# A change to a kernel

A Trainium2 kernel in raw Bass. Each change is traced through the code before it is run; then its result is given, and at the end why.

## The inputs

From the reference program:

~~~python
kernel_name = 'mk_adaln_d2_jaxref_r8_f3e6c4'
~~~

The reference program's inputs, by name, type and shape:

~~~text
L0_attn_x: float32 [1, 2048, 256]
L0_attn_Wq: float32 [256, 256]
L0_attn_Wk: float32 [256, 16]
L0_attn_Wv: float32 [256, 16]
L0_attn_Wo: float32 [256, 256]
L0_attn_bo: float32 [256]
L0_ffn_gate_weight: float32 [8, 256]
L0_ffn_wi: float32 [8, 256, 1024]
L0_ffn_wo: float32 [8, 1024, 256]
L0_c: float32 [1, 256]
L0_wmod: float32 [256, 1536]
L1_attn_W_in: float32 [256, 768]
L1_attn_b_in: float32 [768]
L1_attn_W_out: float32 [256, 256]
L1_attn_b_out: float32 [256]
L1_attn_gamma: float32 [256]
L1_attn_beta: float32 [256]
L1_ffn_gate_w: float32 [8, 256]
L1_ffn_w1: float32 [8, 512, 256]
L1_ffn_w2: float32 [8, 256, 512]
L1_ffn_w3: float32 [8, 512, 256]
L1_c: float32 [1, 256]
L1_wmod: float32 [256, 1536]
~~~

## The kernel

This version passes the check below. Parts that the changes do not touch are left out, as marked.

~~~python
import concourse.bass as bass
from concourse import mybir
from contextlib import ExitStack
FP = mybir.dt.float32
BF = mybir.dt.bfloat16
U32 = mybir.dt.uint32
ALU = mybir.AluOpType
ACT = mybir.ActivationFunctionType
AX = mybir.AxisListType
P = 128
T = 2048
D = 256
NT = T // P
KH = D // P
H, HD = 16, 16
GH = 4
NG = H // GH
QC = 512
NC = T // QC
TQ = QC // P
MODS = 6
SA, CA, GA, SB, CB, GB = range(MODS)
# ... lines 23 to 31 left out
KROWS = PROD * HD
BROW = KROWS
# ... lines 34 to 39 left out
def last_bcast(ap, n):
    return ap.unsqueeze(2).to_broadcast([ap.shape[0], ap.shape[1], n])
def stepper(eng, sem, count):
    def step(ins):
        count[0] += 1
        ins.then_inc(sem, 1)
        eng.wait_ge(sem, count[0])
    return step
def quarter(ap, q):
    return ap[:, TQ * q:TQ * (q + 1), :]
# ... lines 50 to 52 left out
        last = nc.vector.bn_stats(k.stats[:, i, :], k.x[:, i, :])
    step(last)
    for i in tiles:
        last = nc.vector.bn_aggr(k.mv[:, i, :], k.stats[:, i, :])
# ... lines 57 to 61 left out
    last = nc.vector.bn_stats(k.stats[:, i, :], k.x[:, i, :])
# ... lines 63 to 73 left out
def ln_apply(nc, dve, step, k, q, scale, shift, rstd_ready, h_ready):
# ... lines 75 to 77 left out
        last = nc.vector.tensor_scalar(k.h[:, i, :], k.x[:, i, :], k.mv[:, i, 0:1], k.rstd[:, i:i + 1],
                                       ALU.subtract, ALU.mult)
# ... lines 80 to 82 left out
    nc.vector.tensor_tensor(hq, hq, bcast(shift, TQ), ALU.add).then_inc(h_ready, 1)
# ... lines 84 to 92 left out
        last = nc.scalar.activation(k.h[:, i, :], k.x[:, i, :], ACT.Identity, bias=k.nbias[:, i:i + 1],
                                    scale=k.rstd[:, i:i + 1])
    last.then_inc(norm_ready, 1)
def ln_modulate(nc, dve, step, k, q, scale, shift, norm_ready, h_ready):
# ... lines 97 to 99 left out
    nc.vector.tensor_tensor(hq, hq, bcast(shift, TQ), ALU.add).then_inc(h_ready, 1)
def transpose_quarter(nc, k, src, q, banks):
    out = []
    for half in range(KH):
        for i in range(TQ):
            last = nc.tensor.transpose(banks[half][:, P * i:P * (i + 1)],
# ... lines 106 to 114 stand in the diff
PAIRED = NC
ORDER = ([(c, 0) for c in range(NC)] + [(NC - 1, g) for g in range(1, NG)]
         + [(c, g) for c in range(NC - 2, -1, -1) for g in range(1, NG)])
def front_schedule():
    groups = list(ORDER)
    units = [(s, kt) for s, (c, g) in enumerate(groups) for kt in range(TQ * (c + 1))]
# ... lines 121 to 130 left out
    NU = len(units)
# ... lines 132 to 142 left out
    extras = {u: [] for u in range(NU + 1)}
    for s, (c, g) in enumerate(groups):
        if (c, g) == [t for t in groups if t[0] == c][-1]:
            first = min(start[s] + TQ * (c + 1) + 2, NU - len(order) + 1) if c else NU
            for n, (kind, t) in enumerate(order):
                extras[min(first + n, NU)].append((kind, TQ * c + t))
    entries = []
    pre, n = [], 0
    for c in range(NC):
        for count in EARLY.get(c, ()):
# ... lines 153 to 165 stand in the diff
            first_use.setdefault(ch[4][0], min(u for u in range(NU) if issued[u] > n))
    per_unit, halves, k = [], [], 0
    for u in range(NU + 1):
        mine = [("P", n) for n in range(ready[u], ready[u + 1])] if u < NU else []
        first = len(entries)
        entries += mine + extras[u]
# ... lines 172 to 179 left out
    return groups, units, chunks, pairs, halves, start, upto, entries, len(pre), per_unit
def phase_front(nc, k, a, sem, sb):
    groups, units, chunks, pairs, halves, start, upto, entries, NPRE, per_unit = front_schedule()
    at = {e: r for r, e in enumerate(entries)}
    place = {e: h for h, e in enumerate(halves)}
    last_of = {c: max(s for s, (cc, g) in enumerate(groups) if cc == c) for c in range(NC)}
# ... lines 186 to 192 stand in the diff
        ring = [ctx.enter_context(nc.psum_tensor(f"f_r{s}", [P, QC], FP)) for s in range(RING)]
        ot = ctx.enter_context(nc.psum_tensor("f_o", [P, QC], FP))
        pj = [sc[1][:, 0, :], sc[1][:, 1, :], ot[:, :]]
        wq, wo = sb("wq", [P, KH, D]), sb("wo", [P, KH, D])
# ... lines 197 to 209 stand in the diff
        prob = sb("prob", [P, 2, GH, QC])
        mpart = sb("mpart", [P, 2, GH, TQ, NC])
        mneg, m2, m2t = sb("mneg", [P, GH, TQ]), sb("m2", [P, 2, GH, TQ], BF), sb("m2t", [P, NS, 32], BF)
        causal, unread = sb("causal", [P, QC]), sb("unread", [P, RING, QC], BF)
# ... lines 214 to 228 stand in the diff
        wqd_ready = sem("f_wqd_ready")
        silu_done, col_done, col_ready, wk_ready = sem("f_silu_done"), sem("f_col_done"), sem("f_col_ready"), sem("f_wk_ready")
        var1_ready, rstd1_ready, xh_ready = sem("f_var1_ready"), sem("f_rstd1_ready"), sem("f_xh_ready")
        tp_done, hT_ready, pj_done, part_done = sem("f_tp_done"), sem("f_hT_ready"), sem("f_pj_done"), sem("f_part_done")
        spilled = [sem(f"f_spilled{n}") for n in range(3)]
        q_in = [sem(f"f_q_in{c}") for c in range(NC)]
        q_rest = sem("f_q_rest")
        ring_done, ring_used = sem("f_ring_done"), [sem(f"f_ring_used{b}") for b in range(RING)]
        gates_ready, wo_ready, bias_added = sem("f_gates_ready"), sem("f_wo_ready"), sem("f_bias_added")
        s_done, e_done, masked = sem("f_s_done"), sem("f_e_done"), sem("f_masked")
        pv_done, o_copied = sem("f_pv_done"), sem("f_o_copied")
        rows_ready, rows_in = sem("f_rows_ready"), [sem(f"f_rows_in{s}") for s in range(NS)]
        zero_set, zeroed, marks_set, marked = sem("f_zero_set"), sem("f_zeroed"), sem("f_marks_set"), sem("f_marked")
        var2_ready, rstd2_ready = sem("f_var2_ready"), sem("f_rstd2_ready")
        block = ctx.enter_context(nc.Block())
        def bank(r):
            return ring[r % RING]
        def uses(r):
            return r // RING + 1
        @block.tensor
        def _(pe):
            def free(r):
                if r >= RING:
                    pe.wait_ge(ring_used[r % RING], uses(r) - 1)
            def turn(c):
                pe.wait_ge(xh_ready, c + 1)
                if c:
                    pe.wait_ge(hT_ready, 2 * c)
# ... lines 257 to 261 left out
            def project(c, j):
                pe.wait_ge(hT_ready, 2 * c + 2)
# ... lines 264 to 269 left out
            def take_away(c, step, j):
                pe.wait_ge(part_done, 9 * c + 3 * step + j + 1)
                piece = ks[:, QC * c:QC * (c + 1)] if j == 2 else parts[:, c % 2, step, j, :]
                nc.tensor.matmul(pj[j], minus[:, 1 + step if j == 2 else 0, :], piece, start=False, stop=True,
                                 skip_group_check=True).then_inc(pj_done, 1)
            def vals(r, c):
                free(r)
                pe.wait_ge(hT_ready, 2 * c + 2)
                for i in range(TQ):
                    for t in range(KH):
                        last = nc.tensor.matmul(bank(r)[:, HD * i:HD * (i + 1)], hT[:, c % 2, t, P * i:P * (i + 1)],
                                                wv[:, t, :], start=(t == 0), stop=(t == KH - 1))
# ... lines 282 to 292 stand in the diff
                c, g = groups[s]
                pe.wait_ge(part_done, 9 * (c + 1))
                pe.wait_ge(q_in[c], 16 * QLOADS)
                if c == 0 and g:
                    pe.wait_ge(q_rest, 16 * QLOADS)
            def maxima_product(dst, s, hs, qt, ck, w):
# ... lines 299 to 308 left out
            def first_pass(r, n):
# ... lines 310 to 316 left out
                maxima_product(bank(r)[:, 0:w], s, hs, qt, ck, w).then_inc(ring_done, 1)
            def out_turn(r, i):
# ... lines 319 to 322 left out
                last.then_inc(ring_done, 1)
            def norm_turn(r, i):
                free(r)
                ra = at[("A", i)]
                pe.wait_ge(ring_used[ra % RING], uses(ra))
                for t in range(KH):
                    last = nc.tensor.transpose(bank(r)[:, P * t:P * (t + 1)], on[:, i % 2, P * t:P * (t + 1)], k.ident[:, :])
                last.then_inc(ring_done, 1)
            def out_project(r, i):
                free(r)
                rb = at[("B", i)]
                pe.wait_ge(ring_used[rb % RING], uses(rb))
# ... lines 335 to 338 left out
                last.then_inc(ring_done, 1)
# ... lines 340 to 355 left out
            def values(u):
# ... lines 357 to 365 left out
                for j in range(GH):
                    last = nc.tensor.matmul(ot[32 * j:32 * (j + 1), off:QC], vaug[:, kt, :],
                                            prob[:, u % 2, j, off:QC], start=(kt == 0), stop=(kt == TQ * (c + 1) - 1),
                                            tile_position=(0, 32 * j))
                last.then_inc(pv_done, 1)
            pe.wait_ge(silu_done, 1)
            pe.wait_ge(wmod_in[0], 16)
            for m in range(2):
# ... lines 374 to 381 stand in the diff
            pe.wait_ge(wq_in, 16 * 3)
            pe.wait_ge(wk_ready, 1)
# ... lines 384 to 407 left out
            for u, (s, kt) in enumerate(units):
                mine, more, copies = per_unit[u]
                if kt == 0:
                    pe.wait_ge(rows_in[s], 16 * NROWDMA)
# ... lines 412 to 421 left out
            values(NU - 1)
            for r in per_unit[NU][1]:
                entry(r)
# ... lines 425 to 436 stand in the diff
                for half in range(KH):
                    act.wait_ge(tp_done, 2 * c + half + 1)
                    nc.scalar.activation(hT[:, c % 2, half, :], sc[0][:, half, :], ACT.Identity,
                                         bias=modcol[:, 0, half:half + 1], scale=modcol[:, 1, half:half + 1]).then_inc(hT_ready, 1)
            def piece(c, step, j):
                act.wait_ge(pj_done, 9 * c + 3 * step + j + 1)
                if j == 2:
                    nc.scalar.activation(ks[:, QC * c:QC * (c + 1)], pj[2], ACT.Identity, bias=kpart[:, 3:4],
                                         scale=kpart[:, 0:1]).then_inc(part_done, 1)
                else:
                    if c >= 2:
# ... lines 448 to 457 stand in the diff
                               bank(r)[:, 0:D]).then_inc(ring_used[r % RING], 1)
            def entry(r):
                kind, n = entries[r]
                if kind == "M":
# ... lines 462 to 464 left out
            def copy_out(s):
# ... lines 466 to 468 left out
                nc.scalar.copy(oT[c][:, g, :], ot[:, :]).then_inc(o_copied, 1)
# ... lines 470 to 504 left out
        def _(dve):
            step = stepper(dve, k.dve_step, k.dve_steps)
            def stats(c):
                dve.wait_ge(x_in[c], 16)
# ... lines 509 to 516 left out
                                                   ALU.subtract, ALU.mult)
                last.then_inc(xh_ready, 1)
            def copy_v(r, c):
# ... lines 520 to 537 stand in the diff
                t = qt % TQ
                w = (t + 1) * P if ck == c else QC
                dve.wait_ge(ring_done, r + 1)
                if ck == c:
                    nc.vector.tensor_tensor_reduce(unread[:, r % RING, 0:w], bank(r)[:, 0:w], causal[:, QC - w:QC], 1.0, NEG,
                                                   ALU.add, ALU.max, mpart[:, s % 2, hs, t, ck:ck + 1]).then_inc(ring_used[r % RING], 1)
                else:
                    nc.vector.reduce_max(mpart[:, s % 2, hs, t, ck:ck + 1], bank(r)[:, 0:w], AX.X).then_inc(ring_used[r % RING], 1)
                if n + 1 == upto[s]:
                    for m in range(max(0, r - RING + 1), r + 1):
                        dve.wait_ge(ring_used[m % RING], uses(m))
# ... lines 549 to 552 left out
                    nc.vector.transpose(m2t[:, s, :], m2[:, :, :, :].rearrange("p s h t -> p (s h t)")).then_inc(rows_ready, 1)
            def normalise(r, i):
                dve.wait_ge(ring_done, r + 1)
                heads = bank(r)[:, :].rearrange("p (h d) -> p h d", d=32)
                step(nc.vector.reciprocal(inv[:, i % 2, :], heads[:, :, HD]))
                nc.vector.tensor_tensor(on[:, i % 2, :].rearrange("p (h d) -> p h d", d=HD), heads[:, :, 0:HD],
                                        last_bcast(inv[:, i % 2, :], HD), ALU.mult).then_inc(ring_used[r % RING], 1)
            def add_out(r, i):
                dve.wait_ge(ring_done, r + 1)
                dve.wait_ge(bias_added, i // TQ + 1)
                nc.vector.tensor_tensor(k.x[:, i, :], k.x[:, i, :], bank(r)[:, 0:D], ALU.add).then_inc(ring_used[r % RING], 1)
                dve.wait_ge(ring_used[r % RING], uses(r))
# ... lines 565 to 587 left out
            normal(2)
            normal(3)
            dve.wait_ge(causal_set, 2)
# ... lines 591 to 598 stand in the diff
                entry(r)
            dve.wait_ge(rstd2_ready, NC)
        @block.sync
        def _(sp):
# ... lines 603 to 617 stand in the diff
                    sp.dma_start(k.q_dram[c, part, :, :].rearrange("(t p) n -> p t n", p=P),
                                 parts[:, c % 2, part, :, :]).then_inc(spilled[part], 16)
            def load_queries(c, h0, h1, landed):
                for part in range(3):
                    sp.wait_ge(spilled[part], 16 * (c + 1))
                src = k.q_dram[c, :, :, :].rearrange("s (d h) n -> (s d) (h n)", d=HD)[:, QC * h0:QC * h1]
                dst = qs[:, c, :, :].rearrange("r h n -> r (h n)")[:, QC * h0:QC * h1]
                for row, count in ((0, 3 * HD), (3 * HD, 3 * HD), (6 * HD, HD)):
                    sp.dma_start(dst[row:row + count, :], src[0:count, :]).then_inc(landed, 16)
            def rows(s):
# ... lines 628 to 653 stand in the diff
                    with nc.allow_non_contiguous_dma(reason="7680 numbers, off the critical path"):
                        for n in range(3):
                            sp.dma_start(side[:, :, n, 0], marks[:, n, :].bitcast(FP)).then_inc(marked, 16)
            sp.wait_ge(marked, 16 * 3)
        @block.gpsimd
        def _(pool):
# ... lines 660 to 677 left out
            pool.wait_ge(causal_set, 1)
            nc.gpsimd.affine_select(out=causal[:, QC - P:QC], in_=causal[:, QC - P:QC], compare_op=ALU.is_ge, fill=NEG,
                                    base=0, pattern=[[-1, P]], channel_multiplier=1).then_inc(causal_set, 1)
# ... lines 681 to 693 stand in the diff
                pool.wait_ge(xh_ready, NC)
                for t in range(KH):
                    nc.gpsimd.tensor_tensor(wo[:, t, :], wo[:, t, :], k.mod[:, 0, GA, :], ALU.mult).then_inc(wo_ready, 1)
                nc.gpsimd.tensor_tensor(bo[:, :], bo[:, :], k.mod[:, 0, GA, :], ALU.mult).then_inc(done, 1)
                pool.wait_ge(done, 1)
            def add_bias(c):
                nc.gpsimd.tensor_tensor(quarter(k.x, c), quarter(k.x, c), bcast(bo[:, :], TQ), ALU.add).then_inc(bias_added, 1)
# ... lines 701 to 708 left out
            for u, (s, kt) in enumerate(units):
                if u == 12:
# ... lines 711 to 716 stand in the diff
                    off = (kt - TQ * groups[s][0]) * P
                    for pair in range(2):
                        pool.wait_ge(e_done, place[("E", u, pair)] + 1)
                        block_ = prob[:, u % 2, 2 * pair:2 * pair + 2, off:off + P]
                        nc.gpsimd.affine_select(out=block_, in_=block_, compare_op=ALU.is_ge, fill=0.0, base=0,
# ... lines 722 to 729 left out
def load_mix(sp, k, a):
    def load(dst, src):
        sp.dma_start(dst, src).then_inc(k.mix_in, 16)
# ... lines 733 to 737 left out
    for dst, src in ((k.gamma, a.L1_attn_gamma), (k.beta, a.L1_attn_beta), (k.bq, a.L1_attn_b_in[0:D])):
        sp.dma_start(dst[:, :], src.rearrange("(t p) -> p t", p=P),
                     allow_slow_non_contiguous=True).then_inc(k.mix_in, 16)
def phase_router(nc, k, a, sem, layer, gate_w):
    ctx = ExitStack()
    L = f"r{layer}_"
    with ctx:
        def sb(name, shape, dt=FP):
            return ctx.enter_context(nc.sbuf_tensor(L + name, shape, dt))
        rows = Named()
        rows.x, rows.mv, rows.rstd, rows.nbias, rows.h = k.x, k.mv, k.rstd, k.nbias, k.h
        if layer == 0:
            hx = sb("hx", [P, NT, DW])
            rows.h = hx[:, :, 0:D]
# ... lines 752 to 757 stand in the diff
        ptot = ctx.enter_context(nc.psum_tensor(L + "ptot", [P, NT, E], FP))
        gT = sb("gT", [P, KH, E])
        hT = sb("hT", [P, 2, KH, QC]) if layer == 0 else k.hT1[:, :].rearrange("p (s t n) -> p s t n", s=2, t=KH)
        plT = ctx.enter_context(nc.psum_tensor(L + "plT", [P, QC], FP))
        lT = sb("lT", [P, 2, QC])
        logits = sb("logits", [P, NT, E])
        top = sb("top", [P, NT, 8])
# ... lines 765 to 784 left out
        if layer == 1:
# ... lines 786 to 796 left out
            kept_x = sem(L + "kept_x")
# ... lines 798 to 800 left out
            inv_ready = sem(L + "inv_ready")
            inv_done = sem(L + "inv_done")
            raw = sb("raw", [P, 2, 3, 1024])
            raw_in = [sem(f"{L}raw_in{s}") for s in range(2)]
            w_done = sem(L + "w_done")
            w_copied = sem(L + "w_copied")
        bias_ready = sem(L + "bias_ready")
        norm_ready = sem(L + "norm_ready")
        h_ready = sem(L + "h_ready")
        gate_in = sem(L + "gate_in")
        tp_done = sem(L + "tp_done")
        hT_ready = sem(L + "hT_ready")
        lT_done = sem(L + "lT_done")
        lT_ready = sem(L + "lT_ready")
        log_done = sem(L + "log_done")
        delta_ready = sem(L + "delta_ready")
        exp_done = sem(L + "exp_done")
        chosen_ready = sem(L + "chosen_ready")
        rank_done = sem(L + "rank_done")
        iota_ready = sem(L + "iota_ready")
        if layer == 0:
            slots_ready = sem(L + "slots_ready")
        sent = sem(L + "sent")
        block = ctx.enter_context(nc.Block())
        KSEL = layer + 1
        @block.sync
        def _(sp):
            with nc.allow_non_contiguous_dma(reason="2048 numbers, off the critical path"):
# ... lines 829 to 834 stand in the diff
                for e in range(2):
                    load_weights0(sp, k, a, e, e)
                load_mix(sp, k, a)
                sp.wait_ge(kept_x, 16 * NC)
            else:
# ... lines 840 to 848 left out
                xv = k.sum1[0:T, :].rearrange("(i p) d -> p i d", p=P)
                for q in range(NC):
                    sp.dma_start(xv[:, TQ * q:TQ * (q + 1), :], quarter(k.x, q)).then_inc(kept_x, 16)
# ... lines 852 to 854 left out
        def _(pe):
# ... lines 856 to 871 left out
            def logit(q):
                pe.wait_ge(hT_ready, 2 * q + 2)
# ... lines 874 to 886 left out
            for q in range(NC):
                pe.wait_ge(h_ready, q + 1)
                if q >= 2:
                    pe.wait_ge(hT_ready, 2 * (q - 1))
# ... lines 891 to 898 left out
                if layer == 1 and q == 1:
                    pe.wait_ge(hT_ready, 2 * (q + 1))
# ... lines 901 to 903 left out
            turn_logit(NC - 1)
            if layer == 1:
# ... lines 906 to 911 stand in the diff
            nc.tensor.matmul(ptot[:, :, :].rearrange("p i e -> p (i e)"), k.ones_bf[:, :], rhs,
                             start=True, stop=True).then_inc(rank_done, 1)
            if layer == 1:
# ... lines 915 to 927 left out
        def _(act):
            def copy_weights(e):
                for m in range(3):
                    act.wait_ge(w_done, 3 * e + m + 1)
                    for half in range(2):
                        nc.scalar.copy(k.w1T[:, e, m, 512 * half:512 * (half + 1)],
                                       tp[(3 * e + m) % 2][half][:, :]).then_inc(w_copied, 1)
            ln_normal(nc, act, rows, 0, bias_ready, norm_ready)
            ln_normal(nc, act, rows, 1, bias_ready, norm_ready)
            def copy_logit(q):
# ... lines 938 to 940 left out
                nc.scalar.copy(lT[0:E, q % 2, :], plT[0:E, :]).then_inc(lT_ready, 1)
            for q in range(NC):
                if q >= 2:
                    act.wait_ge(lT_done, q - 1)
                for half in range(KH):
                    act.wait_ge(tp_done, 2 * q + half + 1)
                    nc.scalar.copy(hT[:, q % 2, half, :], tp[q % 2][half][:, :]).then_inc(hT_ready, 1)
# ... lines 948 to 954 left out
            if layer == 1:
                copy_weights(1)
                copy_weights(2)
# ... lines 958 to 963 stand in the diff
        @block.vector
        def _(dve):
            step = stepper(dve, k.dve_step, k.dve_steps)
            tt, ts = nc.vector.tensor_tensor, nc.vector.tensor_scalar
# ... lines 968 to 975 left out
            dve.wait_ge(iota_ready, 3 if layer == 0 else 6)
# ... lines 977 to 1009 left out
            if layer == 0:
# ... lines 1011 to 1015 left out
                step(tt(tmp[2][:, :, :], rank[:, :, :], bcast(blk[0][:, :], NT), ALU.add))
                step(tt(tmp[2][:, :, :], tmp[2][:, :, :], one_hot[0][:, :, :], ALU.mult))
                step(nc.vector.reduce_sum(small[1][:, :], tmp[2][:, :, :], AX.X))
                step(ts(small[2][:, :], tok[:, :], float(E * CAP), None, ALU.add))
                step(tt(small[3][:, :], small[1][:, :], small[2][:, :], ALU.subtract))
# ... lines 1021 to 1026 stand in the diff
                step(ts(cnt_i[:, :], cnt_i[:, :], 7, None, ALU.arith_shift_right))
                step(nc.vector.tensor_copy(blk[0][:, :], cnt_i[:, :]))
                step(nc.vector.tensor_tensor_scan(blk[1][:, :], cont[:, 0:1, 1:E + 1].rearrange(flat), blk[0][:, :], 0.0,
                                                  ALU.mult, ALU.add))
# ... lines 1031 to 1045 left out
                dve.sem_inc(inv_ready, 1)
# ... lines 1047 to 1088 left out
        def _(pool):
# ... lines 1090 to 1114 left out
            else:
                rows = k.h_rows.rearrange("(i p) d -> p i d", p=P)
                for q in range(NC):
                    pool.wait_ge(h_ready, q + 1)
                    pool.dma_start(rows[:, TQ * q:TQ * (q + 1), :], quarter(k.h, q)).then_inc(sent, 16)
                pool.wait_ge(sent, 16 * NC)
def phase_experts0(nc, k, a, sem):
    NI = F0 // P
    RT = [(0, P), (P, P), (2 * P, CAP - 2 * P)]
    ctx = ExitStack()
    with ctx:
# ... lines 1126 to 1215 left out
        def _(act):
            act.sem_inc(gelu_done, 2)
            with act.Fori(0, E // 2) as i:
                for s in range(2):
# ... lines 1220 to 1222 left out
                    nc.scalar.copy(rowsT[:, s, 1, :], pt[1][:, :]).then_inc(rowsT_ready, 1)
# ... lines 1224 to 1227 left out
        def _(dve):
            dve.sem_inc(o_copied, 2)
# ... lines 1230 to 1244 left out
            for t in range(KH):
                rn = RT[2][1]
                nc.vector.tensor_copy(gb2[rn * t:rn * (t + 1), :],
                                      k.mod[rn * t:rn * (t + 1), 0, GB, P * t:P * (t + 1)]).then_inc(gb_ready, 1)
# ... lines 1249 to 1253 left out
        def _(pool):
            for e in range(E):
                s = e % 2
                for r, (r0, rn) in enumerate(RT):
                    pool.wait_ge(o_copied, e * 3 + r + 1 + 2)
                    if rn == P:
                        nc.gpsimd.indirect_dma_start(
                            out=k.sum0, out_offset=bass.IndirectOffsetOnAxis(ap=rows[:, s, r, D:D + 1].bitcast(U32), axis=0),
                            in_=outr[:, s, r, :], in_offset=None, compute_op=ALU.add).then_inc(stored[s], 16)
                    else:
                        nc.gpsimd.indirect_dma_start(
                            out=halves, out_offset=bass.IndirectOffsetOnAxis(ap=side[:, s, 0:1].bitcast(U32), axis=0),
                            in_=outr[:, s, r, 0:P], in_offset=None, compute_op=ALU.add).then_inc(stored[s], 16)
            for s in range(2):
                pool.wait_ge(stored[s], 16 * STORES * (E // 2))
def phase_mix(nc, k, a, sem):
    ctx = ExitStack()
    with ctx:
        def sb(name, shape, dt=FP):
            return ctx.enter_context(nc.sbuf_tensor("m_" + name, shape, dt))
# ... lines 1274 to 1276 left out
        tp = [ps(f"tp{t}", [P, QC]) for t in range(KH)]
# ... lines 1278 to 1308 left out
        x_in = [sem(f"m_x_in{q}") for q in range(NC)]
# ... lines 1310 to 1330 left out
        def _(sp):
            xv = k.sum0[0:T, :].rearrange("(i p) d -> p i d", p=P)
            for q in range(NC):
                sp.dma_start(quarter(k.x, q), xv[:, TQ * q:TQ * (q + 1), :]).then_inc(x_in[q], 16)
        @block.gpsimd
        def _(pool):
# ... lines 1337 to 1357 left out
            def add_gated(q):
# ... lines 1359 to 1362 left out
                nc.gpsimd.tensor_tensor(quarter(k.x, q), quarter(k.x, q), quarter(k.h, q), ALU.add).then_inc(hb_ready, 1)
# ... lines 1364 to 1385 left out
        def _(dve):
# ... lines 1387 to 1420 left out
            gate = k.mod[:, 1, GA, :]
# ... lines 1422 to 1488 left out
        def _(act):
# ... lines 1490 to 1493 left out
            def turned(q):
                for half in range(KH):
                    act.wait_ge(tp_done, 2 * q + half + 1)
                    nc.scalar.activation(xnT[:, half, QC * q:QC * (q + 1)], tp[half][:, :], ACT.Identity,
                                         bias=k.beta[:, half:half + 1], scale=k.gamma[:, half:half + 1]).then_inc(xnT_ready, 1)
# ... lines 1499 to 1511 left out
            nc.scalar.copy(wqT[:, :, :].rearrange("p t n -> p (t n)"), pwc[:, :]).then_inc(wqT_ready, 1)
# ... lines 1513 to 1601 left out
def phase_experts1(nc, k, a, sem, out):
    FT = F1 // P
    ctx = ExitStack()
    with ctx:
# ... lines 1606 to 1608 left out
        py = [ctx.enter_context(nc.psum_tensor(f"e1_y{s}", [P, D], FP)) for s in range(2)]
# ... lines 1610 to 1624 left out
        x_in = [sem(f"e1_x_in{s}") for s in range(2)]
# ... lines 1626 to 1638 left out
        def _(pe):
            def expert_of(b):
                return pe.value_load(k.block_expert[0:1, bass.ds(b, 1)], min_val=0, max_val=E - 1)
            def transpose_rows(i, s):
                b = 2 * i + s
                pe.wait_ge(x_in[s], i * 16 + 16)
# ... lines 1645 to 1697 left out
        def _(act):
            def rows(i, s):
                b = 2 * i + s
                act.wait_ge(t_done, b + 1)
                nc.scalar.copy(xT[:, s, :, :], px[:, :, :]).then_inc(xT_ready, 1)
            def silu(i, s, peeled):
# ... lines 1704 to 1707 left out
                nc.scalar.activation(g[:, s, :], pg[s][:, :], ACT.Silu).then_inc(silu_ready, 1)
            def gate_weights(i, s):
                e = act.value_load(k.block_expert[0:1, bass.ds(2 * i + s, 1)], min_val=0, max_val=E - 1)
                nc.scalar.copy(wg[:, s, :], k.w1T[:, e, 0, :]).then_inc(wg_ready, 1)
# ... lines 1712 to 1729 left out
        def _(dve):
            def gate(b):
# ... lines 1732 to 1752 left out
            nc.vector.tensor_tensor(w_part[:, :], w_part[:, :], pw[:, 1, :], ALU.add).then_inc(w_step, 1)
            dve.wait_ge(w_step, 2)
            nc.vector.tensor_tensor(w_row[:, :], w_part[:, :], pw[:, 0, :], ALU.add).then_inc(w_step, 1)
# ... lines 1756 to 1774 left out
        def _(pool):
            def gather(b, s, peeled=False):
                if not peeled:
                    pool.wait_ge(t_done, b - 1)
                nc.gpsimd.indirect_dma_start(
                    out=xb[:, s, :], out_offset=None, in_=k.h_rows,
                    in_offset=bass.IndirectOffsetOnAxis(ap=k.tok_of[:, b:b + 1], axis=0)).then_inc(x_in[s], 16)
            def scatter(b, s):
# ... lines 1783 to 1785 left out
                nc.gpsimd.indirect_dma_start(
                    out=k.sum1, out_offset=bass.IndirectOffsetOnAxis(ap=k.row_of[:, b:b + 1], axis=0),
                    in_=y[:, s, :], in_offset=None, compute_op=ALU.add).then_inc(stored[s], 16)
# ... lines 1789 to 1797 left out
    a.L0_attn_x = aps["L0_attn_x"]
# ... lines 1799 to 1807 left out
    a.L0_wmod = aps["L0_wmod"]
# ... lines 1809 to 1819 left out
    a.L1_wmod = aps["L1_wmod"]
# ... lines 1821 to 1823 left out
def build(nc, a, out, upto=99):
    ctx = ExitStack()
    with ctx:
        def sem(name):
            return ctx.enter_context(nc.semaphore(name))
        early = []
        def early_sem(name):
            early.append(nc.alloc_semaphore(name=name))
            return early[-1]
        def sbuf(stack, name, shape, dt=FP):
            return stack.enter_context(nc.sbuf_tensor("k_" + name, shape, dt))
        k = Named()
        k.disp = nc.dram_tensor("disp0", [E * CAP + T, DW], FP).ap()
        k.sum0 = nc.dram_tensor("sum0", [T + E * CAP, D], FP).ap()
# ... lines 1838 to 1841 left out
        k.sum1 = nc.dram_tensor("sum1", [T + BLK, D], FP).ap()
        k.tok_of = sbuf(ctx, "tok_of", [P, NB], U32)
        k.row_of = sbuf(ctx, "row_of", [P, NB], U32)
        k.x = sbuf(ctx, "x", [P, NT, D])
        k.h = sbuf(ctx, "h", [P, NT, D])
        k.mod = sbuf(ctx, "mod", [P, 2, MODS, D])
        k.mv = sbuf(ctx, "mv", [P, NT, 2])
        k.var = sbuf(ctx, "var", [P, NT])
        k.rstd = sbuf(ctx, "rstd", [P, NT])
        k.mhalf = sbuf(ctx, "mhalf", [P, NT])
        k.weight = sbuf(ctx, "weight", [P, 2, NT])
        k.block_expert = sbuf(ctx, "block_expert", [P, NB], U32)
        k.ident = sbuf(ctx, "ident", [P, P])
        k.ident_bf = sbuf(ctx, "ident_bf", [P, P], BF)
        k.maskq = sbuf(ctx, "maskq", [P, P], BF)
        k.before = sbuf(ctx, "before", [P, P], BF)
# ... lines 1858 to 1860 left out
        with ExitStack() as attn:
            phase_front(nc, k, a, early_sem, lambda name, shape, dt=FP: sbuf(attn, name, shape, dt))
# ... lines 1863 to 1900 left out
    for g, part in enumerate((0, 0, 0, 1, 1, 1, 2)):
# ... lines 1902 to 1932 left out
~~~

## The check

Each version is built for the chip and then run in the instruction-level simulator with its race detector on. The run must end, and the outputs must be finite and agree with the reference within bounds. A version can fail by a data race, a semaphore race, a deadlock, NaN or inf, wrong values, a read of memory that it has not written, or a refusal by the build. The simulator fills memory that was never written with NaN and refuses most reads of bytes that still belong to an earlier tile.

## Change 1, to the kernel above

~~~diff
--- before.py
+++ after.py
@@ -106,9 +106,11 @@
                                        src[:, TQ * q + i, P * half:P * (half + 1)], k.ident[:, :])
         out.append(last)
     return out
-PRE = 44
-EARLY = {2: (2, 2, 2, 1, 1, 1, 1, 1, 1), 3: (3, 3, 3, 2, 2, 2, 2, 2, 2)}
+PRE = 45
+EARLY = {2: (2,) * 9, 3: (3,) * 9}
 MARGIN = 4
+GATE_AT = 8
+MOD_ORDER = [GA, SB, CB, GB]
 RING = 3
 QLOADS = 3
 COPIES = 3
@@ -153,13 +155,10 @@
             pre += [("P", n + j) for j in range(count)]
             n += count
         pre.append(("V", c))
-    for m in range(PRE - n):
-        pre.append(("P", n + m))
-        if m % 2 == 0 and m // 2 < 6:
-            pre.append(("M", m // 2))
-    assert ("M", 5) in pre
-    for e in pre:
-        entries.append(e)
+    assert n == PRE
+    entries += pre
+    for n, m in enumerate(MOD_ORDER):
+        extras[1 + n].append(("M", m))
     first_use = {}
     for n, ch in enumerate(chunks):
         if ch[4]:
@@ -186,7 +185,7 @@
     NU, NS = len(units), len(groups)
     diags = {u: n for n, u in enumerate(u for u, (s, kt) in enumerate(units) if kt >= TQ * groups[s][0])}
     last_unit = {start[s + 1] - 1 if s + 1 < NS else NU - 1: s for s in range(NS)}
-    NROWDMA = 8
+    NROWDMA = 4
     ctx = ExitStack()
     with ctx:
         sc = [ctx.enter_context(nc.psum_tensor(f"f_s{s}", [P, 2, QC], FP)) for s in range(2)]
@@ -197,13 +196,14 @@
         wqd = sb("wq_by_d", [P, KH, D])
         wk1, wk, wv = sb("wk1", [P, KH, HD]), sb("wk_rep", [P, KH, P]), sb("wv", [P, KH, HD])
         bo, kpart = sb("bo", [P, D]), sb("kpart", [P, 4])
-        c_col, silu_c = sb("c_col", [P, 2, KH]), sb("silu_c", [P, 2, KH, P])
-        wmod = sb("wmod", [P, 2, KH, MODS * D])
+        c_col, silu_c = sb("c_col", [P, 2, KH]), sb("silu_c", [P, KH, P])
+        wmod = sb("wmod", [P, KH, MODS * D])
         modcol = sb("modcol", [P, 2, KH])
-        gate_mag, gate_sgn = sb("gate_mag", [P, 2, D]), sb("gate_sgn", [P, 2, D])
+        gate_mag, gate_sgn = sb("gate_mag", [P, D]), sb("gate_sgn", [P, D])
         xh = k.h[:, 0:2 * TQ, :].rearrange("p (s i) d -> p s i d", s=2)
         hT = k.h[:, 2 * TQ:4 * TQ, :].rearrange("p i d -> p (i d)").rearrange("p (s t n) -> p s t n", s=2, t=KH)
-        parts = sb("q_parts", [P, 2, 3, KH, QC], BF)
+        room = sb("room", [P, 3 * KH * QC])
+        parts = room[:, :].bitcast(BF).rearrange("p (c s t n) -> p c s t n", c=2, s=3, t=KH)
         ks, vaug = sb("ks", [P, T], BF), sb("vaug", [P, NT, 32])
         qs = sb("qs", [P, NC, H, QC], BF)
         minus = sb("minus", [P, 3, P], BF)
@@ -214,15 +214,15 @@
         kept = k.h[:, :, :].rearrange("p i d -> p (i d)").rearrange("p (s g n) -> p s g n", s=2, g=NG)
         own = sb("oT", [P, 2, NG, QC])
         oT = [own[:, 0], own[:, 1], kept[:, 0], kept[:, 1]]
-        spare = wmod[:, 0, :, :].rearrange("p t n -> p (t n)")
+        spare = wmod[:, :, :].rearrange("p t n -> p (t n)")
         inv = sb("inv_sum", [P, 2, H])
         on = spare[:, 0:2 * D].rearrange("p (s d) -> p s d", s=2)
         onT = spare[:, 2 * D:4 * D].rearrange("p (s t n) -> p s t n", s=2, t=KH)
         ZW = E * CAP // P * DW // 2
-        zeros = wmod[:, 1, :, :].rearrange("p t n -> p (t n)")[:, 0:ZW]
+        zeros = room[:, 0:ZW]
         marks = sb("marks", [P, 3, E * CAP // P], U32)
         x_in = [sem(f"f_x_in{c}") for c in range(NC)]
-        c_in, wmod_in = sem("f_c_in"), [sem(f"f_wmod_in{n}") for n in range(3)]
+        c_in, wmod_in = sem("f_c_in"), [sem(f"f_wmod_in{n}") for n in range(2)]
         wq_in, const_in, wo_in = sem("f_wq_in"), sem("f_const_in"), sem("f_wo_in")
         half_set, ident_set, minus_set, causal_set = sem("f_half_set"), sem("f_ident_set"), sem("f_minus_set"), sem("f_causal_set")
         pool_step = sem("f_pool_step")
@@ -282,11 +282,9 @@
                 last.then_inc(ring_done, 1)
             def mod_rows(r, n):
                 free(r)
-                layer, piece = divmod(n, 3)
-                pe.wait_ge(wmod_in[1 + layer], 16)
+                pe.wait_ge(wmod_in[1], 16)
                 for t in range(KH):
-                    last = nc.tensor.matmul(bank(r)[:, :], silu_c[:, layer, t, :],
-                                            wmod[:, layer, t, 512 * piece:512 * (piece + 1)],
+                    last = nc.tensor.matmul(bank(r)[:, 0:D], silu_c[:, t, :], wmod[:, t, D * n:D * (n + 1)],
                                             start=(t == 0), stop=(t == KH - 1))
                 last.then_inc(ring_done, 1)
             def queries(s):
@@ -374,8 +372,8 @@
                 for half in range(KH):
                     for t in range(KH):
                         last = nc.tensor.matmul(ot[:, 2 * m + half:2 * m + half + 1],
-                                                wmod[:, 0, t, D * m + P * half:D * m + P * (half + 1)],
-                                                silu_c[:, 0, t, 0:1], start=(t == 0), stop=(t == KH - 1))
+                                                wmod[:, t, D * m + P * half:D * m + P * (half + 1)],
+                                                silu_c[:, t, 0:1], start=(t == 0), stop=(t == KH - 1))
             last.then_inc(col_done, 1)
             pe.wait_ge(ident_set, 1)
             turn(0)
@@ -425,12 +423,10 @@
         @block.scalar
         def _(act):
             xv = a.L0_attn_x[0, :, :].rearrange("(i p) d -> p i d", p=P)
-            for c in range(NC):
-                act.dma_start(quarter(k.x, c), xv[:, TQ * c:TQ * (c + 1), :]).then_inc(x_in[c], 16)
+            act.dma_start(quarter(k.x, 0), xv[:, 0:TQ, :]).then_inc(x_in[0], 16)
             act.wait_ge(c_in, 16 * 2)
-            nc.scalar.activation(silu_c[:, :, :, :].rearrange("p l t n -> p (l t) n"),
-                                 last_bcast(c_col[:, :, :].rearrange("p l t -> p (l t)"), P),
-                                 ACT.Silu).then_inc(silu_done, 1)
+            for layer, dst in enumerate((silu_c[:, :, :], k.mod[:, 1, GB, :].rearrange("p (t n) -> p t n", t=KH))):
+                nc.scalar.activation(dst, last_bcast(c_col[:, layer, :], P), ACT.Silu).then_inc(silu_done, 1)
             def copy_turned(c):
                 if c >= 2:
                     act.wait_ge(ring_done, at[("V", c - 2)] + 1)
@@ -448,10 +444,8 @@
                         act.wait_ge(spilled[step], 16 * (c - 1))
                     nc.scalar.copy(parts[:, c % 2, step, j, :], pj[j]).then_inc(part_done, 1)
             def copy_mod(r, n):
-                layer, third = divmod(n, 3)
                 act.wait_ge(ring_done, r + 1)
-                nc.scalar.copy(k.mod[:, layer, :, :].rearrange("p m d -> p (m d)")[:, 512 * third:512 * (third + 1)],
-                               bank(r)[:, :]).then_inc(ring_used[r % RING], 1)
+                nc.scalar.copy(k.mod[:, 0, n, :], bank(r)[:, 0:D]).then_inc(ring_used[r % RING], 1)
             def copy_norm(r, i):
                 act.wait_ge(ring_done, r + 1)
                 nc.scalar.copy(onT[:, i % 2, :, :].rearrange("p t n -> p (t n)"),
@@ -520,18 +514,19 @@
                 dve.wait_ge(ring_done, r + 1)
                 nc.vector.tensor_copy(vaug[:, TQ * c:TQ * (c + 1), 0:HD],
                                       bank(r)[:, 0:TQ * HD].rearrange("p (i d) -> p i d", d=HD)).then_inc(ring_used[r % RING], 1)
-            def gates(layer):
-                for n in range(3):
-                    r = at[("M", 3 * layer + n)]
-                    dve.wait_ge(ring_used[r % RING], uses(r))
-                m = k.mod[:, layer, :, :].rearrange("p (b m) d -> p b m d", b=2)
-                step(nc.vector.tensor_scalar_add(m[:, :, 1, :], m[:, :, 1, :], 1.0))
-                gate = m[:, :, 2, :]
-                step(nc.vector.tensor_scalar(gate_sgn[:, :, :], gate, 0.0, 2.0, ALU.is_ge, ALU.mult))
-                step(nc.vector.scalar_tensor_tensor(gate_mag[:, :, :], gate, -1.0, gate, ALU.mult, ALU.max))
-                step(nc.vector.tensor_scalar_max(gate_mag[:, :, :], gate_mag[:, :, :], 0.25))
-                step(nc.vector.scalar_tensor_tensor(gate, gate_sgn[:, :, :], -1.0, gate_mag[:, :, :], ALU.add, ALU.mult))
-                dve.sem_inc(gates_ready, 1)
+            def have(m):
+                r = at[("M", m)]
+                dve.wait_ge(ring_used[r % RING], uses(r))
+            def gate_row(m):
+                have(m)
+                gate = k.mod[:, 0, m, :]
+                step(nc.vector.tensor_scalar(gate_sgn[:, :], gate, 0.0, 2.0, ALU.is_ge, ALU.mult))
+                step(nc.vector.scalar_tensor_tensor(gate_mag[:, :], gate, -1.0, gate, ALU.mult, ALU.max))
+                step(nc.vector.tensor_scalar_max(gate_mag[:, :], gate_mag[:, :], 0.25))
+                step(nc.vector.scalar_tensor_tensor(gate, gate_sgn[:, :], -1.0, gate_mag[:, :], ALU.add, ALU.mult))
+            def scale_row(m):
+                have(m)
+                step(nc.vector.tensor_scalar_add(k.mod[:, 0, m, :], k.mod[:, 0, m, :], 1.0))
             def maxima(r, n):
                 s, hs, qt, ck, mate = chunks[n]
                 c, g = groups[s]
@@ -591,8 +586,12 @@
             for r in range(NPRE):
                 entry(r)
             for u in range(NU):
-                if u in (2, 4):
-                    gates(u // 2 - 1)
+                if u == GATE_AT:
+                    gate_row(GA)
+                    dve.sem_inc(gates_ready, 1)
+                if u == NU - 6:
+                    scale_row(CB)
+                    gate_row(GB)
                 for r in per_unit[u][0] + per_unit[u][1]:
                     entry(r)
             for r in per_unit[NU][1]:
@@ -603,15 +602,17 @@
             for layer, col in enumerate((a.L0_c, a.L1_c)):
                 sp.dma_start(c_col[:, layer, :], col.rearrange("a (t p) -> p (a t)", p=P),
                              allow_slow_non_contiguous=True).then_inc(c_in, 16)
-            wm = [w.rearrange("(t p) n -> p t n", p=P) for w in (a.L0_wmod, a.L1_wmod)]
-            sp.dma_start(wmod[:, 0, :, 0:512], wm[0][:, :, 0:512]).then_inc(wmod_in[0], 16)
+            wm = a.L0_wmod.rearrange("(t p) n -> p t n", p=P)
+            xv = a.L0_attn_x[0, :, :].rearrange("(i p) d -> p i d", p=P)
+            sp.dma_start(wmod[:, :, 0:2 * D], wm[:, :, 0:2 * D]).then_inc(wmod_in[0], 16)
             for w, dst in ((a.L0_attn_Wq, wq), (a.L0_attn_Wk, wk1), (a.L0_attn_Wv, wv)):
                 sp.dma_start(dst[:, :, :], w.rearrange("(t p) n -> p t n", p=P)).then_inc(wq_in, 16)
             sp.dma_start(kpart[:, :], a.kpart).then_inc(const_in, 16)
             sp.dma_start(bo[:, :], a.L0_attn_bo.partition_broadcast(P)).then_inc(const_in, 16)
+            for c in range(1, NC):
+                sp.dma_start(quarter(k.x, c), xv[:, TQ * c:TQ * (c + 1), :]).then_inc(x_in[c], 16)
+            sp.dma_start(wmod[:, :, 2 * D:MODS * D], wm[:, :, 2 * D:MODS * D]).then_inc(wmod_in[1], 16)
             sp.dma_start(wo[:, :, :], a.L0_attn_Wo.rearrange("(t p) n -> p t n", p=P)).then_inc(wo_in, 16)
-            sp.dma_start(wmod[:, 0, :, 512:MODS * D], wm[0][:, :, 512:MODS * D]).then_inc(wmod_in[1], 16)
-            sp.dma_start(wmod[:, 1, :, :], wm[1]).then_inc(wmod_in[2], 16)
             def spill(c):
                 for part in range(3):
                     sp.wait_ge(part_done, 9 * c + 3 * part + 2)
@@ -628,26 +629,24 @@
                 c, g = groups[s]
                 sp.wait_ge(rows_ready, s + 1)
                 for b in range(4):
-                    for part in range(2):
-                        dst = qs[BROW + part:BROW + part + 1, c, GH * g:GH * (g + 1), :]\
-                            .rearrange("o h (t b r) -> o (h t) b r", b=4, r=32)[:, :, b, :]
-                        sp.dma_start(dst, m2t[32 * b + NT * part:32 * b + NT * (part + 1), s, :]).then_inc(rows_in[s], 16)
+                    dst = qs[BROW:BROW + 2, c, GH * g:GH * (g + 1), :].rearrange("o h (t b r) -> o (h t) b r", b=4, r=32)[:, :, b, :]
+                    sp.dma_start(dst, m2t[32 * b:32 * (b + 1), s, :]).then_inc(rows_in[s], 16)
             spill(0)
             load_queries(0, 0, GH, q_in[0])
             load_queries(0, GH, H, q_rest)
             for c in range(1, NC):
                 spill(c)
+                load_queries(c, 0, H, q_in[c])
                 if c >= 2:
                     rows(c - 2)
-                load_queries(c, 0, H, q_in[c])
             for s in range(2, NS):
                 rows(s)
-                if s == 2:
+                if s == 8:
                     sp.wait_ge(zero_set, 1)
                     flat = k.disp[0:E * CAP, :].rearrange("(p r) d -> p (r d)", p=P)
                     for half in range(2):
                         sp.dma_start(flat[:, ZW * half:ZW * (half + 1)], zeros[:, :]).then_inc(zeroed, 16)
-                if s == 6:
+                if s == 12:
                     sp.wait_ge(zeroed, 16 * 2)
                     sp.wait_ge(marks_set, 3)
                     side = k.disp[0:E * CAP, D:DW].rearrange("(p r) (n two) -> p r n two", p=P, two=2)
@@ -681,13 +680,15 @@
             pool.wait_ge(pool_step, 3)
             nc.gpsimd.affine_select(out=k.before[:, :], in_=k.ones_bf[:, :], compare_op=ALU.is_gt, fill=0.0,
                                     base=0, pattern=[[1, P]], channel_multiplier=-1)
-            pool.wait_ge(ring_done, at[("M", 5)] + 1)
-            nc.gpsimd.memset(zeros[:, :], 0.0).then_inc(zero_set, 1)
             per = E * CAP // P
             for n, (base, each) in enumerate(((T, 1), (2 * T, 2), (2 * T + 1, 2))):
                 nc.gpsimd.iota(marks[:, n, :], pattern=[[each, per]], base=base,
                                channel_multiplier=each * per).then_inc(marks_set, 1)
             done = sem("f_bias_step")
+            def clear():
+                for part in range(3):
+                    pool.wait_ge(spilled[part], 16 * NC)
+                nc.gpsimd.memset(zeros[:, :], 0.0).then_inc(zero_set, 1)
             def fold_gate():
                 pool.wait_ge(gates_ready, 1)
                 pool.wait_ge(wo_in, 16)
@@ -711,6 +712,8 @@
                     fold_gate()
                 if u in range(13, 17):
                     add_bias(u - 13)
+                if u == 24:
+                    clear()
                 if u in rstd_after:
                     rstd2(rstd_after[u])
                 if u in diags:
@@ -752,6 +755,9 @@
             side = hx[:, :, D:DW].rearrange("p i (n two) -> p i n two", two=2)
             side_set = sem(L + "side_set")
             kept_x = sem(L + "kept_x")
+            wmod = sb("wmod", [P, KH, MODS * D])
+            gate_mag, gate_sgn = sb("gate_mag", [P, 2, D]), sb("gate_sgn", [P, 2, D])
+            wmod_in, rows_done, mod_ready = sem(L + "wmod_in"), sem(L + "rows_done"), sem(L + "mod_ready")
         tp = [[ctx.enter_context(nc.psum_tensor(f"{L}tp{s}{t}", [P, QC], FP)) for t in range(KH)] for s in range(2)]
         plog = ctx.enter_context(nc.psum_tensor(L + "plog", [P, NT, E], FP))
         prank = ctx.enter_context(nc.psum_tensor(L + "prank", [P, NT, E], FP))
@@ -829,6 +835,7 @@
                 for t in range(KH):
                     sp.dma_start(gT[:, t, :], gate_w[:, P * t:P * (t + 1)].rearrange("e p -> p e")).then_inc(gate_in, 16)
             if layer == 0:
+                sp.dma_start(wmod[:, :, :], a.L1_wmod.rearrange("(t p) n -> p t n", p=P)).then_inc(wmod_in, 16)
                 xv = k.sum0[0:T, :].rearrange("(i p) d -> p i d", p=P)
                 for q in range(NC):
                     sp.dma_start(xv[:, TQ * q:TQ * (q + 1), :], quarter(k.x, q)).then_inc(kept_x, 16)
@@ -906,6 +913,14 @@
                 pe.wait_ge(hT_ready, 2 * NC)
                 turn_weights(1)
                 turn_weights(2)
+            if layer == 0:
+                pe.wait_ge(wmod_in, 16)
+                pe.wait_ge(hT_ready, 2 * NC)
+                for n in range(3):
+                    for t in range(KH):
+                        last = nc.tensor.matmul(tp[n // 2][n % 2][:, :], k.mod[:, 1, GB, P * t:P * (t + 1)], wmod[:, t, QC * n:QC * (n + 1)],
+                                                start=(t == 0), stop=(t == KH - 1))
+                    last.then_inc(rows_done, 1)
             pe.wait_ge(chosen_ready, 1)
             rhs = chosen_bf[:, :, :].rearrange("p i e -> p (i e)")
             nc.tensor.matmul(prank[:, :, :].rearrange("p i e -> p (i e)"), k.before[:, :], rhs, start=True, stop=True)
@@ -958,6 +973,11 @@
             for j in range(KSEL):
                 act.wait_ge(delta_ready, j + 1)
                 nc.scalar.activation(ex[j][:, :, :], tmp[j][:, :, :], ACT.Exp).then_inc(exp_done, 1)
+            if layer == 0:
+                for n in range(3):
+                    act.wait_ge(rows_done, n + 1)
+                    nc.scalar.copy(k.mod[:, 1, 2 * n:2 * n + 2, :].rearrange("p m d -> p (m d)"),
+                                   tp[n // 2][n % 2][:, :]).then_inc(mod_ready, 1)
             if layer == 1:
                 for e in range(3, E):
                     copy_weights(e)
@@ -1021,6 +1041,14 @@
                 step(tt(small[3][:, :], small[3][:, :], kept[:, :], ALU.mult))
                 step(tt(small[3][:, :], small[3][:, :], small[2][:, :], ALU.add))
                 nc.vector.tensor_copy(scat[:, 0, :], small[3][:, :]).then_inc(slots_ready, 1)
+                dve.wait_ge(mod_ready, 3)
+                m = k.mod[:, 1, :, :].rearrange("p (b m) d -> p b m d", b=2)
+                gate = m[:, :, 2, :]
+                step(nc.vector.tensor_scalar_add(m[:, :, 1, :], m[:, :, 1, :], 1.0))
+                step(ts(gate_sgn[:, :, :], gate, 0.0, 2.0, ALU.is_ge, ALU.mult))
+                step(nc.vector.scalar_tensor_tensor(gate_mag[:, :, :], gate, -1.0, gate, ALU.mult, ALU.max))
+                step(nc.vector.tensor_scalar_max(gate_mag[:, :, :], gate_mag[:, :, :], 0.25))
+                step(nc.vector.scalar_tensor_tensor(gate, gate_sgn[:, :, :], -1.0, gate_mag[:, :, :], ALU.add, ALU.mult))
             else:
                 step(ts(blk[0][:, :], run[:, :, NT - 1], float(BLK - 1), None, ALU.add))
                 step(nc.vector.tensor_copy(cnt_i[:, :], blk[0][:, :]))
~~~

### Trace

1. Hunks in order.
   - Schedule: `PRE = 45`, new `EARLY`, `MOD_ORDER`; the `M` entries leave `pre` and go to `extras[1..4]`.
   - `NROWDMA` 8 to 4.
   - `wmod`, `silu_c` lose the layer axis, `gate_mag`, `gate_sgn` their axis of 2; `room` holds `parts` and later `zeros`; `wmod_in` has two semaphores.
   - `mod_rows` and the column matmuls use the smaller `wmod`.
   - ACT loads one x quarter and writes two SiLU results, the second in `k.mod[:, 1, GB, :]`; `copy_mod` writes one row.
   - DVE: `gates` becomes `have`, `gate_row`, `scale_row`, run at `u == 8` and `NU - 6`.
   - SP: loads reordered; `rows` sends 32 source partitions per DMA; `load_queries` comes before `rows(c - 2)`; zero fill moves to s == 8, marks to s == 12.
   - Pool: a `ring_done` wait and a memset leave the start; `clear()` runs at u == 24.
   - Router 0: new `wmod`, gate tiles, three semaphores, a load, six matmuls, three copies, five DVE steps.

2. Schedule counts. 2·9 + 3·9 = 45 = `PRE`, so `assert n == PRE` holds. With four heads, four query tiles and c + 1 key chunks, group (0,0) has 16 chunks and (1,0) has 32. The first 18 chunks, in the c = 2 stage, reach two chunks of (1,0); chunks 18 to 44, in the c = 3 stage, stay in it. Those need `part_done >= 18` and `q_in[1]`. SP gives `q_in[1]` in its c = 1 trip, `spill(1)` then `load_queries(1, ...)`, with only `spill(0)` and its loads ahead. Nothing there waits on a c = 2 chunk.

3. Does the new SP order lock? For c = 2: `spill(2)`, load, then `rows(0)`, which needs `rows_ready` 1, after chunk 15. For c = 3: `spill(3)`, load, then `rows(1)`, which needs chunk 47. Chunks 45 to 47 need only group (1,0)'s queries. Loading before `rows` moves the queries away from a blocking wait. ACT at c = 3 wants `spilled[step] >= 32`, supplied by `spill(1)`, so there is no cycle.

4. `M` in the unit loop. The entries are (M,2), (M,3), (M,4), (M,5), at u = 1, 2, 3, 4. DVE waits in `have(GA)` at u = 8 for the ACT copy. PE's slot wait for that entry needs only earlier ring entries, which DVE takes before u = 8. Pool at u = 12 waits `gates_ready >= 1`, given by the DVE at u = 8; the group (1,0) diagonals, units 8 to 11, are already masked. Slots share `ring_used[b]` between ACT and DVE, but PE admits one use at a time through `free`, so counts stay ordered. The lines building `per_unit` and its `copies`, and the ACT unit loop, are left out; the printed `entry(r)` on ACT selects by kind, with a `"M"` branch.

5. Can `maxima` wait on an ACT copy that itself waits on this group's rows? At the end of a group DVE waits for three ring slots, maybe M slots. Group 1 starts at u = 4 and `MARGIN` is 4, which would put chunk 47 around u = 0, ahead of the first M. The `ready` lines are left out, so that is as far as the arithmetic goes; no printed line closes a cycle.

6. `wmod` columns. The first DMA loads 0:2D under `wmod_in[0]`; the column matmuls read m = 0, 1 only. `mod_rows` reads D·n for n = 2..5, i.e. 512 to 1535, after `wmod_in[1]`. `on` and `onT` overlay flattened words 0..1023, which are t = 0 columns of SA, CA, GA, SB. The first A entries follow group (3,3), s = 6, from u = 72 on or shortly after. The writers wait on `ring_done` of PE turns issued after the M turns; the Trainium skill states matmuls complete in program order. The reuse is ordered.

7. Who still needs SA and CA of layer 0 in `k.mod`? The front uses `modcol`; the printed later reads are GA and GB. Scale and shift of the second norm are CB and SB: SB is copied by ACT, CB gets its 1.0 in `scale_row(CB)`, GB its clamp, both by u = NU - 6. The router's selecting arguments are left out.

8. `room`. 3·2·512 fp32 = 3072 words; as BF 6144, and 2·3·2·512 = 6144. `zeros` had 3072 words to slice from before, and has 3072 now. Is the memset ordered after every reader? `clear` waits each `spilled[part] >= 64`, all four spills, so the DMA reads are over. PE also reads `parts` in `take_away` for steps 0 and 1 (`minus` has three entries, index `1 + step`). `take_away(c, 0, j)` increments `pj_done`; ACT's step 1 `piece` waits for that, then increments `part_done`; `spill` part 1 waits for that. Part 2 covers step 1 the same way. Closed by the `spilled` waits.

9. Zero fill lock? Starts are 0, 4, 12, 24, 40, 56, 72, 88, 100. SP reaches `zero_set` after `rows(8)`; pool sets it at u = 24, behind its earlier diagonals, `fold_gate` and `clear`'s `spilled` waits. Marks follow `zeroed >= 32` at s = 12, so the zero-fill DMAs on `k.disp` are ordered before the marks.

10. `rows` DMA. Destination `qs[BROW:BROW+2, ...]` gives [2, 16, 32], with h stride 512 and t stride 128, so (h t) merges. The source is [32, 32]. Source partition 32b + 16·part + 4h + t comes from the transposed `(s h t)` columns, and flat order gives part first, then h t: the old mapping. Dim 0 alone steps partitions on both sides, as the Trainium skill demands. Does the builder accept unequal shapes? Both hold 1024 elements; the previous form paired [1, 16, 32] with [16, 32], which was only a unit dimension apart. This is a residual doubt. Four DMAs per group give 64 = 16·`NROWDMA`.

11. SiLU. `last_bcast(c_col[:, layer, :], P)` is [P, 2, 128]; both destinations are [P, 2, 128]. PE's `silu_done >= 1` is met by layer 0, the first of two ACT instructions, which complete on a strict FIFO queue. The second result sits in `k.mod[:, 1, GB]`, which no printed front line touches again.

12. x loads. SP issues quarters 1 to 3 without any wait ahead, each on `x_in[c]`; `stats(c)` waits on it. `add_bias` follows `xh_ready >= NC`. Fine.

13. Router 0 PE. Matmuls write `tp[0][0]`, `tp[0][1]`, `tp[1][0]`, 512 fp32, one bank each. The last ACT readers of these banks are the hT copies, and `pe.wait_ge(hT_ready, 2 * NC)` covers all eight. `wmod_in` covers the weights. The stationary slice is 128 columns of `k.mod[:, 1, GB]`, fp32 like the moving operand.

14. Does a copy overwrite the stationary operand too early? Copy n writes rows 2n and 2n+1; only n = 2 covers GB, after `rows_done >= 3`, the end of all six matmuls. DVE waits `mod_ready` 3, then works with `step` between dependents. Rows b·3 + 1 and b·3 + 2 are CA, CB and GA, GB: the old arithmetic. PE sends these before `chosen_ready`, ACT copies after its exps, DVE waits last: no cycle.

15. Space: the front shrinks by 12 KiB of `wmod` and smaller tiles. Router 0 grows by 12 + 4 KiB; its total cannot be formed. Three router semaphores are new and one early one is gone; their total is not printed.

16. Weighing. Every printed hand-over closes. The riskiest new access is the memset over `room`, closed by `pool.wait_ge(spilled[part], 16 * NC)` for all three parts. What remains is builder acceptance of the [2, 16, 32] against [32, 32] DMA and the unseen unit bookkeeping for M. The forecast is a pass.

Verdict before the run: it passes the check (chance of passing: 77 in 100).

### Result

The version passed the check. It also gave the right result on a Trainium2 chip.

## Why change 1 passed

A near version was refused by the build:

~~~text
AssertionError: ran out of SBUF while allocating tensor r1_raw (dt.float32[128, 2, 3, 1024]); need 24576B, have 23332B (base=206012, top=229344)
  line 1960, in kernel: build(nc, named_inputs(aps), out)
  line 1924, in build: phase_router(nc, k, a, sem, 1, a.L1_ffn_gate_w)
  line 810, in phase_router: raw = sb("raw", [P, 2, 3, 1024])
  line 750, in sb: return ctx.enter_context(nc.sbuf_tensor(L + name, shape, dt))
~~~

From that version to this one (the hunks that bear on the fault; 2 others are left out):

~~~diff
--- before.py
+++ after.py
@@ -197,5 +197,5 @@
         wk1, wk, wv = sb("wk1", [P, KH, HD]), sb("wk_rep", [P, KH, P]), sb("wv", [P, KH, HD])
         bo, kpart = sb("bo", [P, D]), sb("kpart", [P, 4])
-        c_col = sb("c_col", [P, 2, KH])
+        c_col, silu_c = sb("c_col", [P, 2, KH]), sb("silu_c", [P, KH, P])
         wmod = sb("wmod", [P, KH, MODS * D])
         modcol = sb("modcol", [P, 2, KH])
@@ -426,7 +426,6 @@
             act.dma_start(quarter(k.x, 0), xv[:, 0:TQ, :]).then_inc(x_in[0], 16)
             act.wait_ge(c_in, 16 * 2)
-            nc.scalar.activation(k.silu[:, :, :, :].rearrange("p l t n -> p (l t) n"),
-                                 last_bcast(c_col[:, :, :].rearrange("p l t -> p (l t)"), P),
-                                 ACT.Silu).then_inc(silu_done, 1)
+            for layer, dst in enumerate((silu_c[:, :, :], k.mod[:, 1, GB, :].rearrange("p (t n) -> p t n", t=KH))):
+                nc.scalar.activation(dst, last_bcast(c_col[:, layer, :], P), ACT.Silu).then_inc(silu_done, 1)
             def copy_turned(c):
                 if c >= 2:
@@ -920,5 +919,5 @@
                 for n in range(3):
                     for t in range(KH):
-                        last = nc.tensor.matmul(tp[n // 2][n % 2][:, :], k.silu[:, 1, t, :], wmod[:, t, QC * n:QC * (n + 1)],
+                        last = nc.tensor.matmul(tp[n // 2][n % 2][:, :], k.mod[:, 1, GB, P * t:P * (t + 1)], wmod[:, t, QC * n:QC * (n + 1)],
                                                 start=(t == 0), stop=(t == KH - 1))
                     last.then_inc(rows_done, 1)
@@ -1875,5 +1874,4 @@
         k.h = sbuf(ctx, "h", [P, NT, D])
         k.mod = sbuf(ctx, "mod", [P, 2, MODS, D])
-        k.silu = sbuf(ctx, "silu", [P, 2, KH, P])
         k.mv = sbuf(ctx, "mv", [P, NT, 2])
         k.var = sbuf(ctx, "var", [P, NT])
~~~

The riskiest point is where layer 1's SiLU lives between the front and router 0, which reads it as a matmul operand. In the near version it sat in `k.silu`, kept for the whole kernel: 2·2·128·4 = 2048 bytes per partition. The message says `r1_raw` needs 24576 bytes and has 23332, so it is 1244 short. That is layer 1's router, which has no use for the tile.

Here layer 0's half is `silu_c`, 1024 bytes freed with the `attn` stack. Layer 1's half borrows `k.mod[:, 1, GB, :]`, whose 256 numbers are exactly KH·P. Dropping 2048 bytes at that allocation leaves 25380, 804 more than `raw` needs.

The rule that decides is the builder's capacity, taken from the message; by the code, a tile of the outer stack counts against every later phase.

The borrowed row must survive until its matmuls have read it. In the front, `copy_mod` writes only `k.mod[:, 0, n, :]`. In router 0, ACT copies into rows 2n and 2n+1, so GB is first overwritten at n = 2, after `act.wait_ge(rows_done, n + 1)` has seen 3. By then all six matmuls that read GB are complete.

The trace in hindsight. The forecast was right. Steps 11 and 14 decided it: the second SiLU result fills the GB row, and its first overwrite is the copy after `rows_done` 3.

Step 6 is false in "from u = 72 on or shortly after". Group (3,3) starts at 72, and `start[s] + TQ * (c + 1) + 2` gives 90 for its first entry of `order`.

Step 15 weighed the front and router 0 but not router 1, where the near version ran out.

Steps 5 and 4 leaned on left-out scheduling lines, step 7 on left-out router arguments. The pass settles the doubts over the M entries and over the [2, 16, 32] against [32, 32] DMA; the chip run also gave the right result.

To carry over. When a value must outlive its phase, count a new outer-stack tile against the tightest later phase as well. If it borrows a buffer written later, check that the overwrite waits for its last reader.
